# A change to a kernel

A Trainium2 kernel in raw Bass. Each change is traced through the code before it is run; then its result is given, and at the end why.

## The inputs

From the reference program:

~~~python
kernel_name = 'mk_gnn_resnorm_d2_gnn_r8_3ecc0a'
~~~

The reference program's inputs, by name, type and shape:

~~~text
x: float32 [6250, 128]
src: int32 [206250]
dst: int32 [206250]
edge_attr_128: float32 [206250, 128]
edge_attr_16: float32 [206250, 16]
edge_weight1: float32 [206250, 1]
L0_gnn_W_lin: float32 [128, 128]
L0_gnn_W_edge: float32 [128, 16]
L0_gnn_att_src: float32 [1, 4, 32]
L0_gnn_att_dst: float32 [1, 4, 32]
L0_gnn_att_edge: float32 [1, 4, 32]
L0_gnn_bias: float32 [128]
L0_gnn_ln_gamma: float32 [128]
L0_gnn_ln_beta: float32 [128]
L1_gnn_Wq: float32 [128, 128]
L1_gnn_Wk: float32 [128, 128]
L1_gnn_Wv: float32 [128, 128]
~~~

## The kernel

This version passes the check below. Parts that the changes do not touch are left out, as marked.

~~~python
import numpy as np
import concourse.bass as bass
from concourse import mybir
F32 = mybir.dt.float32
BF16 = mybir.dt.bfloat16
I32 = mybir.dt.int32
ALU = mybir.AluOpType
ACT = mybir.ActivationFunctionType
AX = mybir.AxisListType
P = 128
NODES, FEAT = 6250, 128
EDGES = 206250
HEADS0, HEADS1 = 4, 8
EDGE_DIM = 16
GROUP = 8
CHUNK_GROUPS = 12
CHUNK_TILES = GROUP * CHUNK_GROUPS
RUNS = P // HEADS0
RUN = CHUNK_TILES * P // RUNS
RUN_TILES = RUN // P
TILES = -(-EDGES // P)
CHUNKS = -(-TILES // CHUNK_TILES)
# ... lines 23 to 25 left out
LAST_TILES = TILES - (CHUNKS - 1) * CHUNK_TILES
LAST_GROUPS = -(-LAST_TILES // GROUP)
NODE_BLOCKS = -(-(NODES + P) // P)
NODE_ROWS = NODE_BLOCKS * P
MROW = FEAT + HEADS0
XROW = MROW + HEADS0
PARTS = 3
WIN = 42
KWIN = PARTS * WIN
PASS_MUL, PASS_SHIFT = 25, 10
MAX_PASSES = (NODES * PASS_MUL >> PASS_SHIFT) + 1
FIN = 4
FIN_NODES = FIN * P
FIN_LAST = 3
LAST_MUL, LAST_SHIFT = 43, 14
RING_COLS = 2 * CHUNK_TILES * XROW
RAW_TILES = 28
RAW_BATCH = 4
LN_EPS = 1e-5
ROOT_MAGIC = 0x5F3759DF
SLOPE = 0.2
NEG = -1e30
# ... lines 48 to 50 left out
def counter(eng, name):
    reg = eng.alloc_register(name)
    eng.reg_mov(reg, 0)
    return reg
def window_starts(eng, regs, base_row, first_group, pass_no):
    eng.reg_load(regs, base_row[0:1, bass.DynSlice(first_group, len(regs))])
    out = []
    for reg in regs:
        eng.reg_add(reg, reg, pass_no * WIN)
        eng.reg_alu(reg, reg, NODES, op=ALU.min)
        out.append(eng.snap(reg, min_val=0, max_val=NODES))
    return out
def rows_start(eng, reg, fin_row, slot, pass_no, nb):
    eng.reg_load(reg, fin_row[0:1, bass.DynSlice(slot, 1)])
    eng.reg_add(reg, reg, pass_no * (nb * P))
    eng.reg_alu(reg, reg, NODE_ROWS - nb * P, op=ALU.min)
    return eng.snap(reg, min_val=0, max_val=NODE_ROWS - nb * P)
def wait_here(eng, sem, value, gate):
    eng.wait_ge(sem, value)
    eng.sem_inc(gate, 1)
def program(nc, xT, xpad, src_idx0, src_tile, dst_tile, dst_row, dst_runs, base_rep, last_rep, base_row,
            ea_turned, ea, ew, w_linT, w_lin, att, w_edge, att_edge, wqkvT, rows, fin_row, ident, iota, node_of, own_tile, sel, sel_heads, fold,
            out):
    S = nc.alloc_semaphore
    def sb(name, shape, dt=F32):
        return nc.alloc_sbuf_tensor(name, shape, dt).ap()
    x_table = nc.dram_tensor("x_table", [NODE_ROWS, XROW], F32, kind="Internal").ap()
    ai_table = nc.dram_tensor("ai_table", [NODE_ROWS, PARTS, HEADS0], BF16, kind="Internal").ap()
    q_table = nc.dram_tensor("q_table", [NODE_ROWS, PARTS, FEAT], BF16, kind="Internal").ap()
    x1_table = nc.dram_tensor("x1_table", [NODE_ROWS, FEAT], F32, kind="Internal").ap()
    kv_table = nc.dram_tensor("kv_table", [NODE_ROWS, 2 * FEAT], F32, kind="Internal").ap()
# ... lines 82 to 92 left out
    sumT = sb("sumT", [P, NODE_ROWS])
# ... lines 94 to 110 left out
    psum = nc.alloc_psum_tensor("psum", [P, 8 * 512], F32).ap()
    bank = [psum[:, i * 512:(i + 1) * 512] for i in range(8)]
    wide = [psum[:, (4 + 2 * i) * 512:(6 + 2 * i) * 512] for i in range(2)]
    dst_i = ring[:, 0:TILES0].bitcast(I32)
# ... lines 115 to 134 left out
    AI = NODE_BLOCKS * HEADS0
# ... lines 136 to 154 left out
    PIECE_PAIRS = 5
    PIECES = NODE_BLOCKS // (2 * PIECE_PAIRS)
    PIECE_NODES = 2 * PIECE_PAIRS * P
    LOADS = ((0, 1), (1, 3), (3, PIECES))
# ... lines 159 to 163 left out
    def prepare_sync(sp):
        sp.dma_start(idx0[0], src_idx0[0, :, :]).then_inc(first_idx_in, 16)
        for to, of in ((w_lin_sb, w_lin), (att_sb, att), (rhs0[:, 0:FEAT], w_linT), (w_edge_sb, w_edge),
                       (att_edge_sb, att_edge), (own_tile_sb, own_tile)):
            sp.dma_start(to, of).then_inc(weights_in, 16)
        for i, (first, past) in enumerate(LOADS):
            pieces = slice(first * PIECE_NODES, past * PIECE_NODES)
# ... lines 171 to 180 left out
    def prepare_gpsimd(pool):
        pool.wait_ge(first_idx_in, 16)
        for t in range(RAW_TILES):
            pool.indirect_dma_start(raw_rows[t], None, xpad, bass.IndirectOffsetOnAxis(idx0[0][:, t:t + 1], 0))\
                .then_inc(raw_in, 16)
        pool.wait_ge(rows_out, 16 * PIECES)
    def prepare_tensor(pe):
        pe.wait_ge(weights_in, 96)
        pe.matmul(bank[0][:, 0:2 * HEADS0], w_lin_sb, att_sb, start=True, stop=True)
        pe.matmul(bank[1][:, 0:HEADS0], w_edge_sb, att_edge_sb, start=True, stop=True).then_inc(folded, 1)
        pe.wait_ge(folded_sb, 1)
        def piece(i):
            for j in range(PIECE_PAIRS):
                pe.wait_ge(rows_copied, PIECE_PAIRS * i + j + 1)
                pe.wait_ge(ai_made, PIECE_PAIRS * i + j + 1)
                for b in range(2):
                    last = pe.matmul(pair_ps[j][:, b * W0:(b + 1) * W0],
                                     xT_sb[:, i * PIECE_NODES + (2 * j + b) * P:][:, 0:P], rhs0, start=True, stop=True)
                last.then_inc(rows_made, 1)
# ... lines 200 to 203 left out
    def prepare_scalar(act):
        for to, of in ((base_i, base_rep), (last_i, last_rep), (base_sb, base_row), (fin_sb, fin_row), (dst_i, dst_tile)):
            act.dma_start(to, of).then_inc(ints_in, 16)
        for to, of in ((ident_sb, ident), (iota_sb, iota), (sel_sb, sel), (sel_heads_sb, sel_heads), (fold_sb, fold), (node_col, node_of), (rows_sb, rows), (w_sb, wqkvT)):
            act.dma_start(to, of).then_inc(consts_in, 16)
        act.sem_inc(rows_copied, PIECE_PAIRS)
        for i in range(PIECES):
# ... lines 211 to 216 left out
    def prepare_vector(dve):
# ... lines 218 to 221 left out
        dve.wait_ge(folded, 1)
        dve.tensor_copy(rhs0[:, FEAT:W0], bank[0][:, 0:2 * HEADS0]).then_inc(folded_sb, 1)
        dve.tensor_tensor(out=we_att.rearrange("p (t h) -> p t h", h=HEADS0),
                          in0=bank[1][:, 0:HEADS0].unsqueeze(1).to_broadcast([P, GROUP, HEADS0]),
                          in1=own_tile_sb.rearrange("p (t h) -> p t h", h=HEADS0), op=ALU.mult)
        with dve.Fori(0, PIECES) as i:
# ... lines 228 to 235 left out
        for part in range(1, PARTS):
            dve.drain()
            dve.tensor_tensor(out=per_block(ai_rest if part == 1 else ai_all),
                              in0=per_block(ai_all if part == 1 else ai_rest),
                              in1=ai_parts[:, :, part - 1, :], op=ALU.subtract)
            dve.drain()
            last = dve.tensor_copy(ai_parts[:, :, part, :], per_block(ai_rest if part == 1 else ai_all))
        last.then_inc(ai_split, 1)
        dve.wait_ge(consts_in, 128)
# ... lines 245 to 277 left out
    shared = dict(
# ... lines 279 to 283 left out
        rhs0=rhs0, raw_rows=raw_rows, raw_in=raw_in, prologue_over=prologue_over, ahead=ahead, back=back, score=score,
        we_att=we_att, ring=ring, idx0=idx0, idx_all=idx_all, idx0_in=idx0_in, idx1=idx1, work=work, dst_all=dst_all, dst_pair=dst_pair, psum=psum, bank=bank, wide=wide)
    first = layer0(nc, S, sb, shared)
    second = layer1(nc, S, sb, shared)
    with nc.Block() as block:
        @block.sync
        def _(eng):
            prepare_sync(eng)
            first[0](eng)
            second[0](eng)
        @block.gpsimd
        def _(eng):
            prepare_gpsimd(eng)
            first[1](eng)
            second[1](eng)
        @block.tensor
        def _(eng):
            prepare_tensor(eng)
            first[2](eng)
            second[2](eng)
        @block.scalar
        def _(eng):
            prepare_scalar(eng)
            first[3](eng)
            second[3](eng)
        @block.vector
        def _(eng):
            prepare_vector(eng)
            first[4](eng)
            second[4](eng)
def layer0(nc, S, sb, shared):
    k = shared
    GP = GROUP * P
    cut = [0]
    def part(cols):
        cut[0] += cols
        return k["work"][:, cut[0] - cols:cut[0]]
# ... lines 321 to 324 left out
    ROWS = CHUNK_GROUPS * HEADS0
# ... lines 326 to 328 left out
    def again(cols):
        used[0] += cols
        return k["work"][:, used[0] - cols:used[0]]
# ... lines 332 to 345 left out
    half_neg = sb("half_neg", [P, FIN])
    y_ps, z_ps, e_ps = k["bank"][2 + 4][:, 0:FIN_NODES], k["bank"][0], k["bank"][3 + 4]
    dn_ps = e_ps[:, 0:FIN * HEADS0]
    q_ps, kv_ps = k["bank"][0], [k["bank"][4], k["bank"][5]]
    sums_copied = S("sums_copied")
    fin_turned = S("fin_turned")
# ... lines 352 to 376 left out
    score = k["score"]
    iota_pass = k["bank"][3][:, 0:WIN]
    node_at = [k["bank"][3][0:KWIN, 64 + u:65 + u] for u in range(2)]
    ex_ps = k["bank"][3][:, P:P + HEADS0 * CHUNK_TILES].rearrange("p (h t) -> p h t", h=HEADS0)
    ahead_ps = k["bank"][3][:, P:P + RUN]
    edge_change = sb("edge_change", [P, RUN + 1])
    ahead, back = k["ahead"], k["back"]
# ... lines 384 to 387 left out
    x_rows = k["ring"][:, 0:2 * CHUNK_TILES * XROW].rearrange("p (t w) -> p t w", w=XROW)
    scores_ps = k["bank"][0][:, 0:CHUNK_TILES * HEADS0]
    dst_ps = k["wide"][0][0:ROWS, :]
    dst_turned = k["bank"][1][:, 0:GROUP * ROWS]
    runs_ps = k["bank"][1][:, 0:RUN]
    small_ps = k["bank"][2]
    rows_ps = [k["wide"][1][0:WIN, u * 512:u * 512 + MROW] for u in range(2)]
    sum_ps = [k["bank"][1 + u][:, 0:WIN] for u in range(2)]
    den_ps = [k["bank"][1 + u][0:HEADS0, P:P + WIN] for u in range(2)]
    idx_in = k["idx0_in"]
    gathered = [S(f"gathered{i}") for i in range(2)]
# ... lines 399 to 411 left out
    sum_rows_copied = S("sum_rows_copied")
    summed = S("summed")
    sums_added = S("sums_added")
    scores_summed = S("scores_summed")
# ... lines 416 to 433 left out
    HALF = CHUNK_GROUPS // 2
    RAW_STEPS = RAW_TILES // RAW_BATCH
    raw_ps = k["bank"][6]
    raw_made_ps = [k["bank"][bank][:, 0:2 * MROW].rearrange("p (b w) -> p b w", b=2) for bank in (7, 2)]
    STEPS = 5
    run_ends = [ahead[:, RUN - 1:RUN], cols[:, 0:1], cols[:, 1:2]]
# ... lines 440 to 446 left out
        def finish(s, nb=FIN):
            with sp.Fori(0, passes) as r:
                v = sp.snap(fin_visit)
                start = rows_start(sp, fin_reg, k["fin_sb"], s, r, nb)
                sp.wait_ge(x_fin_used, v + 1)
                sp.dma_start(blocks(x_fin, nb), k["xpad"][bass.DynSlice(start, nb * P), :]
                             .rearrange("(b p) f -> p b f", p=P)).then_inc(x_fin_in, 16)
                sp.reg_add(fin_visit, fin_visit, 1)
        def next_indices(s):
            sp.wait_ge(chunk_ready, s)
            sp.dma_start(k["idx_all"][:, bass.DynSlice((s + 1) % 2 * CHUNK_TILES, CHUNK_TILES)],
                         k["src_idx0"][bass.DynSlice(s + 1, 1), :, :].rearrange("o p n -> (o p) n")).then_inc(idx_in, 16)
        def chunk(s):
            sp.wait_ge(runs_used, s + 1)
            sp.dma_start(runs_dst, k["dst_runs"][bass.DynSlice(s, 1), :, :].rearrange("o p n -> (o p) n"))\
              .then_inc(runs_in, 16)
            with sp.Fori(0, passes) as r:
                with sp.Fori(0, HALF // 2) as i:
                    for e in range(2):
                        v = sp.snap(visit)
                        first_group = s * CHUNK_GROUPS + 4 * i + 2 * e
                        sp.wait_ge(ea_used, v + 1)
                        sp.dma_start(ea_pair[e], k["ea_turned"][bass.DynSlice(first_group, 2), :, :]
                                     .rearrange("g p e -> p g e")).then_inc(ea_in[e], 16)
                        starts = window_starts(sp, regs, k["base_sb"], first_group, r)
                        for u in range(2):
                            sp.wait_ge(dst_used, 2 * v + u + 1)
                            sp.dma_start(dst_all[u], k["dst_row"][0:1, bass.DynSlice((first_group + u) * GP, GP)]
                                         .to_broadcast([P, GP])).then_inc(dst_in[u], 16)
                            sp.wait_ge(scores_added, 2 * v + u + 1)
                            sp.dma_start(ai_win[:, bass.DynSlice((4 * i + 2 * e + u) * (ROWS + HEADS0), HEADS0)],
                                         k["ai_table"][bass.DynSlice(starts[u], WIN), :, :].rearrange("n s h -> (n s) h"))\
                              .then_inc(ai_in[u], 16)
                        sp.reg_add(visit, visit, 1)
# ... lines 481 to 488 left out
    def on_gpsimd(pool):
        ALL = 16 * CHUNK_TILES
        RAW = 16 * RAW_TILES
        def follow(t, s):
            if t < 16:
                wait_here(pool, dve_to_pe, STEPS * s - STEPS + (2 if t == 8 else 4), pool_gate)
            elif t == 16:
                wait_here(pool, shifted, s, pool_gate)
# ... lines 497 to 504 left out
        def chunk(h, s, tiles, before, first=False):
            if not first:
                wait_here(pool, idx_in, 16 * s, pool_gate)
                wait_here(pool, rows_released, s + 1, pool_gate)
            for t in range(RAW_TILES if first else 0, tiles):
                if t >= 8 and t % 4 == 0 and not first:
                    follow(t, s)
                pool.indirect_dma_start(x_rows[:, h * CHUNK_TILES + t, :], None, k["x_table"],
                                        bass.IndirectOffsetOnAxis(idx[h][:, t:t + 1], 0))\
                    .then_inc(gathered[h], 16)
                if t == 4 and before is not None:
                    pool.wait_ge(gathered[1 - h], before)
                    pool.sem_inc(chunk_ready, 1)
        chunk(0, 0, CHUNK_TILES, None, True)
        PAIRS = CHUNKS // 2 - 1
# ... lines 520 to 534 left out
    def on_tensor(pe):
# ... lines 536 to 540 left out
        def open_scores():
            for half in range(2):
                pe.matmul(dst_ps[:, half * 512:(half + 1) * 512], zeros[:, 0:ROWS], zeros, start=True, stop=False)
        def edge_scores(d, g):
            e = g // 2 % 2
            pe.wait_ge(ea_in[e], 16 * (d * (HALF // 2) + g // 4 + 1))
            for u in range(2):
                last = pe.matmul(scores_ps[:, (g + u) * GROUP * HEADS0:(g + u + 1) * GROUP * HEADS0],
                                 ea_pair[e][:, u, :], k["we_att"], start=True, stop=True)
            last.then_inc(ea_used, 1)
        def scores_group(d, g):
            pe.wait_ge(onehotT_made, d * CHUNK_GROUPS + g + 1)
            pe.wait_ge(ai_in[g % 2], 16 * (d * HALF + g // 2 + 1))
            for half in range(2):
                last = pe.matmul(dst_ps[:, half * 512:(half + 1) * 512], ai_win[:, g * ROWS:(g + 1) * ROWS],
                                 onehotT[g % 2][:, half * 512:(half + 1) * 512], start=False, stop=False)
            last.then_inc(scores_added, 1)
        def close_scores(s):
            for half in range(2):
                last = pe.matmul(dst_ps[:, half * 512:(half + 1) * 512], zeros[:, 0:ROWS], zeros, start=False, stop=True)
            last.then_inc(scores_summed, 1)
            wait_here(pe, dst_copied, s + 1, pe_gate)
            for t in range(GROUP):
                last = pe.transpose(dst_turned[:, t * ROWS:(t + 1) * ROWS], dst_scores[:, t * P:(t + 1) * P],
                                    k["ident_sb"][0:ROWS, 0:ROWS])
            last.then_inc(dst_score_turned, 1)
        def busy(n):
            for _ in range(n):
                pe.matmul(k["bank"][7][0:ROWS, :], zeros[:, 0:ROWS], zeros, start=True, stop=True)
        def maxima(s, keep_busy=False):
            pe.wait_ge(dve_to_pe, STEPS * s + 1)
# ... lines 572 to 608 left out
        def sums_group(c, g):
            u = g % 2
            pe.wait_ge(msg_made, c + g + 1)
            for t in range(GROUP):
                last = pe.matmul(rows_ps[u], onehot[u][:, t, :], message[u][:, t, :], start=t == 0, stop=t == GROUP - 1)
            last.then_inc(rows_summed, 1)
        def turn_sums(c, g):
            u = g % 2
            wait_here(pe, sum_rows_copied, c + g + 1, pe_gate)
            ident = k["ident_sb"][0:WIN, 0:WIN]
            pe.transpose(sum_ps[u], sum_rows[u][:, 0:FEAT], ident)
            pe.transpose(den_ps[u], sum_rows[u][:, FEAT:MROW], ident).then_inc(summed, 1)
        def turn_slot(v, nb):
            wait_here(pe, sums_copied, v + 1, pe_gate)
# ... lines 623 to 633 left out
        def key_values(half, nb):
            for u in range(min(2, nb - 2 * half)):
                b = 2 * half + u
                last = pe.matmul(kv_ps[half][:, u * 2 * FEAT:(u + 1) * 2 * FEAT], x1T[:, b * P:(b + 1) * P],
                                 k["w_sb"][:, FEAT:], start=True, stop=True)
            last.then_inc(kv_made, 1)
        def query(nb):
            for b in range(nb):
                last = pe.matmul(q_ps[:, b * P:(b + 1) * P], x1T[:, b * P:(b + 1) * P], k["w_sb"][:, 0:FEAT],
                                 start=True, stop=True)
            last.then_inc(q_made, 1)
        def finish(last_slot=False):
            with pe.Fori(0, passes) as r:
                v = pe.snap(fin_visit)
                nb = FIN_LAST if last_slot else FIN
                turn_slot(v, nb)
                if not last_slot:
                    query(nb)
                for half in range(2):
                    key_values(half, nb)
                if last_slot:
                    query(nb)
                pe.reg_add(fin_visit, fin_visit, 1)
# ... lines 657 to 694 left out
    def on_scalar(act):
        def copy_dst_scores(s):
            act.wait_ge(scores_summed, s + 1)
            act.activation(dst_scores, dst_ps, ACT.Copy).then_inc(dst_copied, 1)
        def exponentials(s):
            act.wait_ge(shifted, s + 1)
            act.activation(ahead, back, ACT.Exp)
            act.activation(cols[:, 5:6], cols[:, 4:5], ACT.Exp).then_inc(exp_done, 1)
            act.wait_ge(exT_done, s + 1)
            turned = runs_ps.rearrange("p (t q) -> p q t", t=RUN_TILES)
            act.activation(ex_ps.rearrange("p h (c t) -> p (h c) t", t=RUN_TILES), turned, ACT.Copy).then_inc(ex_copied, 1)
        def raw_tiles():
            for i in range(RAW_STEPS):
                act.wait_ge(raw_turned, i + 1)
                act.activation(x_fin, raw_ps, ACT.Copy).then_inc(raw_copied, 1)
                act.wait_ge(raw_rows_set, i + 1)
                for half, made in enumerate(raw_made_ps):
                    rows = x_rows[:, i * RAW_BATCH + 2 * half:i * RAW_BATCH + 2 * half + 2, :]
                    act.activation(rows[:, :, 0:FEAT], made[:, :, 0:FEAT], ACT.Copy)
                    last = act.activation(rows[:, :, MROW:XROW], made[:, :, FEAT:MROW], ACT.Copy)
                last.then_inc(raw_made, 1)
        def copy_sums(groups):
            with act.Fori(0, passes) as r:
                c = act.snap(c_visit)
                for g in range(groups):
                    act.wait_ge(rows_summed, c + g + 1)
                    act.wait_ge(summed, c + g + 1)
                    act.activation(sum_rows[g % 2], rows_ps[g % 2], ACT.Copy).then_inc(sum_rows_copied, 1)
                act.reg_add(c_visit, c_visit, groups)
# ... lines 724 to 728 left out
        def copy_query(v, nb):
            act.wait_ge(q_made, v + 1)
            act.activation(q_rows[:, 0:nb, 0, :], blocks(q_ps, nb), ACT.Copy).then_inc(q_part_copied, 1)
        def copy_key_values(v, half, nb):
            act.wait_ge(kv_made, 2 * v + half + 1)
            cols = min(2, nb - 2 * half) * 2 * FEAT
            act.activation(kv_rows[:, half * FIN_NODES:half * FIN_NODES + cols], kv_ps[half][:, 0:cols], ACT.Copy)
        def finish_slot(s, r, last_slot):
            nb = FIN_LAST if last_slot else FIN
            nodes = nb * P
            v = act.snap(fin_visit)
# ... lines 740 to 755 left out
            if last_slot:
# ... lines 757 to 764 left out
                copy_query(v, nb)
            else:
                copy_query(v, nb)
                for half in range(2):
# ... lines 769 to 781 left out
        def finish(s, last_slot=False):
            with act.Fori(0, passes) as r:
                finish_slot(s, r, last_slot)
# ... lines 785 to 795 left out
    def on_vector(dve):
# ... lines 797 to 803 left out
        before = dve.alloc_register("dve_base_before0")
# ... lines 805 to 810 left out
        for credit, n in ((rows_released, 2), (ea_used, 2), (dst_used, 2), (scores_added, 2), (runs_used, 1),
                          (summed, 2), (x_fin_used, 1), (fin_written, 1), (q_part_copied, 1)):
            dve.sem_inc(credit, n)
        def first_pass():
            dve.drain()
            dve.tensor_copy(k["node_pass"], k["node_col"])
            dve.tensor_copy(iota_pass, k["iota_sb"])
            dve.drain()
        def next_pass():
            dve.drain()
            for numbers in (k["node_pass"], iota_pass):
                dve.tensor_scalar(numbers, numbers, float(WIN), None, ALU.add)
            dve.drain()
        def scores_onehot(u, v, group):
            dve.tensor_scalar(node_at[u], k["node_pass"][0:KWIN, :], k["base_f"][0:KWIN, bass.DynSlice(group, 1)],
                              None, ALU.add)
            dve.drain()
            dve.wait_ge(dst_in[u], 16 * (v + 1))
            dve.wait_ge(scores_added, 2 * v + u + 1)
            dve.tensor_tensor(out=onehotT[u], in0=dst_all[u][0:KWIN, :], in1=node_at[u].to_broadcast([KWIN, GP]),
                              op=ALU.is_equal).then_inc(onehotT_made, 1)
            dve.drain().then_inc(dst_used, 1)
# ... lines 833 to 909 left out
        def make(u, s, tile):
            dve.tensor_tensor(out=onehot[u], in0=iota_pass.unsqueeze(1).to_broadcast([P, GROUP, WIN]),
                              in1=k["drel"][:, bass.DynSlice(s * CHUNK_TILES + tile, GROUP)].unsqueeze(2)
                              .to_broadcast([P, GROUP, WIN]), op=ALU.is_equal)
            dve.tensor_tensor(
                out=message[u].rearrange("p t (f h) -> p t f h", h=HEADS0),
                in0=x_rows[:, bass.DynSlice((s % 2) * CHUNK_TILES + tile, GROUP), 0:MROW]
                .rearrange("p t (f h) -> p t f h", h=HEADS0),
                in1=ex_ps[:, :, bass.DynSlice(tile, GROUP)].rearrange("p h t -> p t h").unsqueeze(2)
                .to_broadcast([P, GROUP, MROW // HEADS0, HEADS0]),
                op=ALU.mult).then_inc(msg_made, 1)
        def add(u, start, group):
            dve.wait_ge(summed, group + 3)
            for sums, part in ((k["sumT"], sum_ps[u]), (k["denT"], den_ps[u])):
                window = sums[:, bass.DynSlice(start, WIN)]
                last = dve.tensor_tensor(out=window, in0=window, in1=part, op=ALU.add)
            last.then_inc(sums_added, 1)
        def roots(nth, times, by_pool):
            if not by_pool:
                inverse_root(dve, rstd[nth], mv[nth][:, :, 1], newton)
                return
            dve.tensor_scalar(rstd[nth][:, 0:FIN_LAST], mv[nth][:, 0:FIN_LAST, 1], LN_EPS, None, ALU.add).then_inc(var_made, 1)
            wait_here(dve, root_made, times, dve_gate)
        def finish(s, by_pool=False):
            nb = FIN_LAST if by_pool else FIN
            nodes = nb * P
            y, z = blocks(y_ps, nb), blocks(z_ps, nb)
            bias, gamma, beta = (k["rows_sb"][:, i * FEAT:(i + 1) * FEAT].unsqueeze(1).to_broadcast([P, nb, FEAT])
                                 for i in range(3))
            with dve.Fori(0, passes) as r:
                v = dve.snap(fin_visit)
                wait_here(dve, fin_turned, v + 1, dve_gate)
                dve.tensor_scalar(rden[:, 0:nb * HEADS0], dn_ps[:, 0:nb * HEADS0], 1e-16, None, ALU.add)
                dve.drain()
                dve.reciprocal(rden[:, 0:nb * HEADS0], rden[:, 0:nb * HEADS0])
                dve.drain()
                dve.tensor_tensor(out=z.rearrange("p b (h d) -> p b h d", h=HEADS0),
                                  in0=y.rearrange("p b (d h) -> p b h d", h=HEADS0),
                                  in1=rden[:, 0:nb * HEADS0].rearrange("p (b h) -> p b h", h=HEADS0).unsqueeze(3)
                                  .to_broadcast([P, nb, HEADS0, FEAT // HEADS0]), op=ALU.mult)
                dve.drain()
                dve.wait_ge(x_fin_in, 16 * (v + 1))
                dve.tensor_tensor(out=z_ps[:, 0:nodes], in0=z_ps[:, 0:nodes], in1=x_fin[:, 0:nodes], op=ALU.add)
                dve.drain()
                dve.tensor_tensor(out=z, in0=z, in1=bias, op=ALU.add)
                dve.drain()
                spread(dve, z, stats[0], mv[0], nb)
                roots(0, 2 * r + 1, by_pool)
                for b in range(nb):
                    dve.tensor_scalar(z[:, b, :], z[:, b, :], mv[0][:, b, 0:1], rstd[0][:, b:b + 1],
                                      ALU.subtract, ALU.mult)
                dve.drain()
                dve.tensor_tensor(out=z, in0=z, in1=gamma, op=ALU.mult)
                dve.drain()
                dve.tensor_tensor(out=z, in0=z, in1=beta, op=ALU.add).then_inc(affine_made, 1)
                wait_here(dve, fin_written, v + 1, dve_gate)
                dve.wait_ge(exp_made, v + 1)
                dve.scalar_tensor_tensor(out=x1s[:, 0:nodes], in0=e_ps[:, 0:nodes], scalar=1.0, in1=x_less[:, 0:nodes], op0=ALU.min, op1=ALU.add)\
                   .then_inc(x_fin_used, 1)
                dve.drain()
                dve.scalar_tensor_tensor(out=x1s[:, 0:nodes], in0=z_ps[:, 0:nodes], scalar=0.0, in1=x1s[:, 0:nodes], op0=ALU.max, op1=ALU.add)
                dve.drain()
                spread(dve, blocks(x1s, nb), stats[1], mv[1], nb)
                roots(1, 2 * r + 2, by_pool)
                dve.scalar_tensor_tensor(out=shift[:, 0:nb], in0=mv[1][:, 0:nb, 0], scalar=-1.0, in1=rstd[1][:, 0:nb], op0=ALU.mult, op1=ALU.mult)\
                   .then_inc(second_made, 1)
                wait_here(dve, q_part_copied, v + 2, dve_gate)
                dve.tensor_tensor(out=blocks(q_ps, nb), in0=blocks(q_ps, nb), in1=q_rows[:, 0:nb, 0, :], op=ALU.subtract)
                dve.drain()
                dve.tensor_copy(q_rows[:, 0:nb, 1, :], blocks(q_ps, nb))
                dve.drain()
                dve.tensor_tensor(out=q_rows[:, 0:nb, 2, :], in0=blocks(q_ps, nb), in1=q_rows[:, 0:nb, 1, :], op=ALU.subtract)\
                   .then_inc(q_split, 1)
                dve.reg_add(fin_visit, fin_visit, 1)
# ... lines 984 to 1046 left out
    shared.update(half_neg=half_neg, kv_out=kv_out, kv_last_out=kv_last_out, first_over=first_over)
    return on_sync, on_gpsimd, on_tensor, on_scalar, on_vector
def spread(dve, y, stats, mv, count):
    for b in range(count):
        dve.bn_stats(stats[:, b, :], y[:, b, :])
    dve.drain()
    for b in range(count):
        dve.bn_aggr(mv[:, b, :], stats[:, b, :])
    dve.drain()
# ... lines 1056 to 1072 left out
def layer1(nc, S, sb, shared):
    k = shared
    GP = GROUP * P
    PAIR_TILES = 2 * GROUP
    BUFS = 3
    PAIRS = GROUPS1 // 2
    CHUNK_PAIRS = CHUNK_GROUPS // 2
    TAIL_PAIRS = PAIRS - CHUNK_PAIRS * (CHUNKS - 1)
    LAST_PAIR_TILES = TILES - (PAIRS - 1) * PAIR_TILES
    LAST_TILES_OF = (GROUP, LAST_PAIR_TILES - GROUP)
    assert PAIRS * 2 == GROUPS1 and 0 < LAST_TILES_OF[1] <= GROUP and CHUNK_PAIRS % (2 * BUFS) == 0 and 2 < TAIL_PAIRS <= CHUNK_PAIRS
    cut = [0]
    def part(cols):
        cut[0] += cols
        return k["ring"][:, cut[0] - cols:cut[0]]
    tiles3 = lambda t: t.rearrange("p (t n) -> p t n", t=PAIR_TILES)
    kv = [tiles3(part(4 * GP)) for _ in range(BUFS)]
    w = [part(2 * GP) for _ in range(2)]
    q_win = [[part(FEAT // 2).bitcast(BF16)[0:KWIN, :] for _ in range(2)] for _ in range(2)]
    prod = part(2 * GP)
    message = [tiles3(part(2 * GP)) for _ in range(2)]
    iota_pass = k["bank"][1][:, 0:WIN]
    node_at = k["bank"][1][0:KWIN, 64:66]
    alpha = k["bank"][1][:, P:P + PAIR_TILES * HEADS1]
    idx = k["idx1"]
    edge_w = part(GROUPS1 * GROUP)
    blocks = lambda t, nb=FIN: t.rearrange("p (b f) -> p b f", b=FIN)[:, 0:nb, :]
    x1_fin, sT, o = (part(FIN_NODES) for _ in range(3))
    stats = part(6 * FIN).rearrange("p (b w) -> p b w", b=FIN)
    mv = part(2 * FIN).rearrange("p (b w) -> p b w", b=FIN)
    rstd, shift, newton = part(FIN), part(FIN), part(2 * FIN)
    assert cut[0] <= RING_COLS
    y_ps = k["bank"][0][:, 0:FIN_NODES]
    GW = PAIR_TILES * WIN
    onehot = [tiles3(k["work"][:, u * GW:(u + 1) * GW]) for u in range(2)]
    onehotT = k["work"][:, 2 * GW:2 * GW + GP].bitcast(BF16)[0:KWIN, :]
    assert 2 * GW + GP <= 5 * GP
    dst_pair = k["dst_pair"]
    sum_ps = [k["bank"][2 + u][:, 0:WIN] for u in range(2)]
    last_sum_ps = k["bank"][0][:, 0:WIN]
    q_ps = k["psum"][:, 4 * 512:8 * 512]
    by_group = lambda t: t.rearrange("p (u c) -> p u c", u=2)
    edge_w_in = S("edge_w_in")
    idx_in = S("idx1_in")
    x1_in = S("x1_in")
    kv_in = [S(f"kv_in{i}") for i in range(BUFS)]
    last_kv_in = [S(f"last_kv_in{u}") for u in range(2)]
    last_made = S("last_made")
    last_summed = S("last_summed")
    w_in = [S(f"w1_in{i}") for i in range(2)]
    q_in = [S(f"q_in{i}") for i in range(2)]
    dst_in = S("dst1_in")
    onehotT_made = S("onehot1T_made")
    q_spread = S("q_spread")
    q_used = S("q_used")
    msg_made = S("msg1_made")
    summed = S("summed1")
    added = S("added1")
    base_moved = S("base_moved")
    x1_used = S("x1_used")
    sums_copied = S("sums1_copied")
    fin_turned = S("fin1_turned")
    root_made = S("root1_made")
    var_made = S("var1_made")
    pool_root_made = S("pool_root1_made")
    rows_made = S("rows1_made")
    written = S("written")
    pe_gate = S("pe1_gate")
    act_gate = S("act1_gate")
    dve_gate = S("dve1_gate")
    pool_gate = S("pool1_gate")
    sp_gate = S("sp1_gate")
    MSG_CREDIT = BUFS
    def on_sync(sp):
# ... lines 1147 to 1150 left out
        def chunk(c, pairs):
            sp.reg_load(regs[:2 * pairs], k["base_sb"][0:1, bass.DynSlice(CHUNK_GROUPS * c, 2 * pairs)])
            for i in range(pairs):
                e = i % 2
                first_group = CHUNK_GROUPS * c + 2 * i
                turn = sp.snap(due)
                sp.wait_ge(onehotT_made, turn)
                sp.dma_start(dst_pair, k["dst_row"][0:1, bass.DynSlice(first_group * GP, 2 * GP)]
                             .to_broadcast([P, 2 * GP])).then_inc(dst_in, 16)
                sp.wait_ge(q_spread, turn)
                for u in range(2):
                    start = sp.snap(regs[2 * i + u], min_val=0, max_val=NODES)
                    sp.dma_start(q_win[e][u], k["q_table"][bass.DynSlice(start, WIN), :, :].rearrange("n s f -> (n s) f"))\
                      .then_inc(q_in[e], 16)
                sp.wait_ge(q_used, turn)
                sp.dma_start(by_group(w[e]), k["ea"][bass.DynSlice(first_group, 2), :, :].rearrange("g p n -> p g n"))\
                  .then_inc(w_in[e], 16)
                sp.reg_add(due, due, 1)
# ... lines 1169 to 1177 left out
    def on_gpsimd(pool):
# ... lines 1179 to 1181 left out
        SUMS_DUE = 12
        def pair(p):
            n = pool.snap(done)
            wait_here(pool, msg_made, n + p + MSG_CREDIT - BUFS + 1, pool_gate)
            for t in range(PAIR_TILES):
                if t == SUMS_DUE:
                    wait_here(pool, summed, n + p + 2, pool_gate)
                tile = p * PAIR_TILES + t
                if tile >= TILES:
                    continue
                if tile == CHUNK_TILES:
                    pool.wait_ge(idx_in, 16)
                index = k["idx0"][1] if tile < CHUNK_TILES else idx
                pool.indirect_dma_start(kv[p % BUFS][:, t, :], None, k["kv_table"][0:NODES + WIN, :],
                                        bass.IndirectOffsetOnAxis(index[:, tile:tile + 1], 0))\
                    .then_inc(last_kv_in[t // GROUP] if p == PAIRS - 1 else kv_in[p % BUFS], 16)
        wait_here(pool, k["kv_out"], passes * (16 * CHUNKS), pool_gate)
        wait_here(pool, k["kv_last_out"], passes * 16, pool_gate)
        with pool.Fori(0, passes) as r:
            wait_here(pool, msg_made, pool.snap(done) + MSG_CREDIT, pool_gate)
            for p in range(PAIRS):
                pair(p)
            pool.reg_add(done, done, PAIRS)
            with pool.Fori(0, passes) as again:
                wait_here(pool, var_made, pool.snap(last_visit) + 1, pool_gate)
                root = rstd[:, 0:FIN_LAST]
                pool.tensor_tensor(out=root, in0=root, in1=k["half_neg"][:, 0:FIN_LAST], op=ALU.pow).then_inc(pool_root_made, 1)
                pool.reg_add(last_visit, last_visit, 1)
    def on_tensor(pe):
        passes = pe.value_load(k["passes_sb"][0:1, 0:1], min_val=1, max_val=MAX_PASSES)
        done = counter(pe, "pe_pairs1")
        fin_visit = counter(pe, "pe_fin_visit1")
        def spread(e):
            for u in range(2):
                for t in range(GROUP):
                    at = u * GP + t * P
                    last = pe.matmul(q_ps[:, at:at + P], onehotT[:, at:at + P], q_win[e][u], start=True, stop=True)
            last.then_inc(q_spread, 1)
        def sums(n, e):
            pe.wait_ge(msg_made, n + MSG_CREDIT + 1)
            for u in range(2):
                for t in range(GROUP):
                    last = pe.matmul(sum_ps[u], message[e][:, u * GROUP + t, :], onehot[e][:, u * GROUP + t, :],
                                     start=t == 0, stop=t == GROUP - 1)
            last.then_inc(summed, 1)
        def last_sums(n, e, r):
            wait_here(pe, rows_made, pe.snap(fin_visit) + 1, pe_gate)
            pe.wait_ge(last_made, r + 1)
            for u in range(2):
                if u:
                    pe.wait_ge(msg_made, n + MSG_CREDIT + 1)
                to = last_sum_ps if u == 0 else sum_ps[1]
                for t in range(LAST_TILES_OF[u]):
                    last = pe.matmul(to, message[e][:, u * GROUP + t, :], onehot[e][:, u * GROUP + t, :],
                                     start=t == 0, stop=t == LAST_TILES_OF[u] - 1)
                last.then_inc(last_summed if u == 0 else summed, 1)
        def finish(nb=FIN):
            with pe.Fori(0, passes) as r:
                v = pe.snap(fin_visit)
                wait_here(pe, rows_made, v + 1, pe_gate)
                wait_here(pe, sums_copied, v + 1, pe_gate)
                for b in range(nb):
                    last = pe.transpose(y_ps[:, b * P:(b + 1) * P], sT[:, b * P:(b + 1) * P], k["ident_sb"])
                last.then_inc(fin_turned, 1)
                pe.reg_add(fin_visit, fin_visit, 1)
        def chunk(pairs, slot_due, last_chunk=False, r=None):
            n = pe.snap(done)
            for i in range(pairs):
                if not last_chunk or i + 1 < pairs:
                    pe.wait_ge(q_used, n + i + 3)
                    spread((i + 1) % 2)
                if slot_due and i == 0:
                    finish()
                if last_chunk and i + 1 == pairs:
                    last_sums(n + i, i % 2, r)
                else:
                    sums(n + i, i % 2)
            pe.reg_add(done, done, pairs)
        with pe.Fori(0, passes) as r:
            wait_here(pe, onehotT_made, pe.snap(done) + 2, pe_gate)
            spread(0)
            chunk(CHUNK_PAIRS, False)
            with pe.Fori(1, CHUNKS - 1) as c:
                chunk(CHUNK_PAIRS, True)
            chunk(TAIL_PAIRS, True, True, r)
            finish(FIN_LAST)
    def on_scalar(act):
# ... lines 1269 to 1275 left out
        def finish(s, due, nb=FIN):
            with act.Fori(0, passes) as r:
                v = act.snap(fin_visit)
                start = rows_start(act, fin_reg, k["fin_sb"], s, r, nb)
                rows_of = lambda table: table[bass.DynSlice(start, nb * P), :].rearrange("(b p) f -> p b f", p=P)
                act.wait_ge(x1_used, v + 1)
                act.dma_start(blocks(x1_fin, nb), rows_of(k["x1_table"])).then_inc(x1_in, 16)
                wait_here(act, added, act.snap(done) + due, act_gate)
                act.wait_ge(fin_turned, v + 1)
                act.activation(sT[:, 0:nb * P], k["sumT"][:, bass.DynSlice(start, nb * P)], ACT.Copy).then_inc(sums_copied, 1)
                wait_here(act, written, 16 * (v + 1), act_gate)
                act.wait_ge(root_made, v + 1)
                for b in range(nb):
                    last = act.activation(o[:, b * FEAT:(b + 1) * FEAT], y_ps[:, b * FEAT:(b + 1) * FEAT], ACT.Identity,
                                          bias=shift[:, b:b + 1], scale=rstd[:, b:b + 1])
                last.then_inc(rows_made, 1)
                act.drain()
                act.dma_start(rows_of(k["out"]), blocks(o, nb)).then_inc(written, 16)
                act.reg_add(fin_visit, fin_visit, 1)
# ... lines 1295 to 1300 left out
    def on_vector(dve):
# ... lines 1302 to 1309 left out
        regs = [dve.alloc_register(f"dve_base1{u}") for u in range(CHUNK_GROUPS)]
        held = [dve.alloc_register(f"dve_base_before1{u}") for u in range(2)]
        for credit, n in ((onehotT_made, 1), (q_spread, 2), (q_used, 2), (msg_made, MSG_CREDIT), (summed, 3), (base_moved, 1)):
            dve.sem_inc(credit, n)
        dve.memset(k["sumT"], 0.0)
# ... lines 1315 to 1319 left out
        def make_node_at(group):
            dve.tensor_scalar(node_at, k["base_f"][0:KWIN, bass.DynSlice(group, 2)], k["node_pass"][0:KWIN, :], None, ALU.add)
        def make_onehotT(e, uses, spread_due):
            dve.reg_add(dst_due, dst_due, 16)
            dve.wait_ge(dst_in, dve.snap(dst_due))
            if spread_due is not None:
                dve.wait_ge(q_spread, spread_due)
            dve.wait_ge(q_in[e], 32 * (uses + 1))
            dve.tensor_tensor(out=by_group(onehotT), in0=by_group(dst_pair)[0:KWIN, :, :],
                              in1=node_at.unsqueeze(2).to_broadcast([KWIN, 2, GP]), op=ALU.is_equal).then_inc(onehotT_made, 1)
        def make_onehot(e, group):
            dve.tensor_tensor(out=onehot[e], in0=iota_pass.unsqueeze(1).to_broadcast([P, PAIR_TILES, WIN]),
                              in1=k["drel"][:, bass.DynSlice(group * GROUP, PAIR_TILES)].unsqueeze(2)
                              .to_broadcast([P, PAIR_TILES, WIN]), op=ALU.is_equal)
        def add(sums_of, reg):
            window = k["sumT"][:, bass.DynSlice(dve.snap(reg, min_val=0, max_val=NODES), WIN)]
            return dve.tensor_tensor(out=window, in0=window, in1=sums_of, op=ALU.add)
        def last_pair(e, buf, group, uses, turn, r, sums_of):
            for u in range(2):
                n = LAST_TILES_OF[u]
                tiles = slice(u * GROUP, u * GROUP + n)
                cols = slice(u * GP, u * GP + n * P)
                heads = slice(u * GROUP * HEADS1, (u * GROUP + n) * HEADS1)
                by_tile = alpha[:, heads].rearrange("p (t h) -> p t h", h=HEADS1)
                dve.wait_ge(last_kv_in[u], 16 * n * (r + 1))
                if u == 0:
                    dve.wait_ge(q_spread, turn)
                dve.tensor_tensor(out=tiles3(q_ps)[:, tiles, :], in0=tiles3(q_ps)[:, tiles, :], in1=kv[buf][:, tiles, 0:FEAT], op=ALU.mult)
                dve.drain()
                if u == 0:
                    dve.wait_ge(w_in[e], 16 * (uses + 1))
                    dve.tensor_tensor(out=prod[:, cols], in0=q_ps[:, cols], in1=w[e][:, cols], op=ALU.mult)
                else:
                    dve.tensor_tensor(out=prod[:, cols], in0=q_ps[:, cols], in1=w[e][:, cols], op=ALU.mult).then_inc(q_used, 1)
                dve.drain()
                dve.tensor_reduce(out=alpha[:, heads], in_=prod[:, cols].rearrange("p (t d) -> p t d", d=FEAT // HEADS1), axis=AX.X, op=ALU.add)
                dve.drain()
                dve.scalar_tensor_tensor(
                    out=by_tile, in0=by_tile, scalar=(FEAT // HEADS1) ** -0.5,
                    in1=edge_w[:, bass.DynSlice((group + u) * GROUP, n)].unsqueeze(2).to_broadcast([P, n, HEADS1]),
                    op0=ALU.mult, op1=ALU.mult)
                dve.drain()
                dve.tensor_tensor(
                    out=message[e][:, tiles, :].rearrange("p t (h d) -> p t h d", h=HEADS1),
                    in0=kv[buf][:, tiles, FEAT:].rearrange("p t (h d) -> p t h d", h=HEADS1),
                    in1=by_tile.unsqueeze(3).to_broadcast([P, n, HEADS1, FEAT // HEADS1]),
                    op=ALU.mult).then_inc(last_made if u == 0 else msg_made, 1)
                if u == 0:
                    dve.wait_ge(summed, turn)
                    add(sum_ps[0], sums_of[0])
                    dve.drain()
                    add(sum_ps[1], sums_of[1]).then_inc(added, 1)
            dve.reg_add(due, due, 1)
        def finish(last_slot=False):
            nb = FIN_LAST if last_slot else FIN
            nodes = nb * P
            with dve.Fori(0, passes) as r:
                v = dve.snap(fin_visit)
                v_last = dve.snap(last_visit)
                wait_here(dve, x1_in, 16 * (v + 1), dve_gate)
                wait_here(dve, fin_turned, v + 2, dve_gate)
                dve.tensor_tensor(out=y_ps[:, 0:nodes], in0=y_ps[:, 0:nodes], in1=x1_fin[:, 0:nodes], op=ALU.add)\
                   .then_inc(x1_used, 1)
                dve.drain()
                spread(dve, blocks(y_ps, nb), stats, mv, nb)
                if last_slot:
                    dve.tensor_scalar(rstd[:, 0:nb], mv[:, 0:nb, 1], LN_EPS, None, ALU.add).then_inc(var_made, 1)
                    wait_here(dve, pool_root_made, v_last + 1, dve_gate)
                    dve.reg_add(last_visit, last_visit, 1)
                else:
                    inverse_root(dve, rstd, mv[:, :, 1], newton)
                dve.scalar_tensor_tensor(out=shift[:, 0:nb], in0=mv[:, 0:nb, 0], scalar=-1.0, in1=rstd[:, 0:nb], op0=ALU.mult, op1=ALU.mult)\
                   .then_inc(root_made, 1)
                dve.reg_add(fin_visit, fin_visit, 1)
        def chunk(c, pairs, r, first_chunk=False, last_chunk=False):
            dve.reg_load(regs[:2 * pairs], k["base_sb"][0:1, bass.DynSlice(CHUNK_GROUPS * c, 2 * pairs)])
            long_uses, short_uses = (dve.snap(reg) for reg in kv_uses)
            even_odd = [dve.snap(reg) for reg in w_uses]
            for i in range(pairs):
                e, buf = i % 2, i % BUFS
                group = CHUNK_GROUPS * c + 2 * i
                sums_of = held if i == 0 else regs[2 * i - 2:2 * i]
                adding = not (first_chunk and i == 0)
                turn = dve.snap(due)
                if last_chunk and i == pairs - 1:
                    last_pair(e, buf, group, even_odd[e] + i // 2, turn, r, sums_of)
                    continue
                dve.wait_ge(kv_in[buf], 16 * PAIR_TILES * ((long_uses if buf == 0 else short_uses) + i // BUFS + 1))
                dve.wait_ge(q_spread, turn)
                dve.tensor_tensor(out=tiles3(q_ps), in0=tiles3(q_ps), in1=kv[buf][:, :, 0:FEAT], op=ALU.mult)
                if adding:
                    dve.wait_ge(summed, turn)
                    add(sum_ps[0], sums_of[0])
                dve.drain()
                dve.wait_ge(w_in[e], 16 * (even_odd[e] + i // 2 + 1))
                dve.tensor_tensor(out=prod, in0=q_ps, in1=w[e], op=ALU.mult).then_inc(q_used, 1)
                if adding:
                    add(sum_ps[1], sums_of[1]).then_inc(added, 1)
                dve.drain()
                dve.tensor_reduce(out=alpha, in_=prod.rearrange("p (t d) -> p t d", d=FEAT // HEADS1), axis=AX.X, op=ALU.add)
                if not last_chunk or i + 2 < pairs:
                    make_node_at(group + 4)
                dve.drain()
                by_tile = alpha.rearrange("p (t h) -> p t h", h=HEADS1)
                dve.scalar_tensor_tensor(
                    out=by_tile, in0=by_tile, scalar=(FEAT // HEADS1) ** -0.5,
                    in1=edge_w[:, bass.DynSlice(group * GROUP, PAIR_TILES)].unsqueeze(2).to_broadcast([P, PAIR_TILES, HEADS1]),
                    op0=ALU.mult, op1=ALU.mult)
                if not last_chunk or i + 1 < pairs:
                    make_onehot(1 - e, group + 2)
                dve.drain()
                dve.tensor_tensor(
                    out=message[e].rearrange("p t (h d) -> p t h d", h=HEADS1),
                    in0=kv[buf][:, :, FEAT:].rearrange("p t (h d) -> p t h d", h=HEADS1),
                    in1=by_tile.unsqueeze(3).to_broadcast([P, PAIR_TILES, HEADS1, FEAT // HEADS1]),
                    op=ALU.mult).then_inc(msg_made, 1)
                dve.reg_add(due, due, 1)
                if not last_chunk or i + 2 < pairs:
                    make_onehotT(e, even_odd[e] + i // 2 + 1, dve.snap(due))
                if i == 0 and not first_chunk:
                    finish()
            for u in range(2):
                dve.reg_mov(held[u], regs[2 * pairs - 2 + u])
            dve.reg_add(kv_uses[0], kv_uses[0], -(-pairs // BUFS))
            dve.reg_add(kv_uses[1], kv_uses[1], pairs // BUFS)
            for e in range(2):
                dve.reg_add(w_uses[e], w_uses[e], (pairs + 1 - e) // 2)
        with dve.Fori(0, passes) as r:
            before = [dve.snap(reg) for reg in w_uses]
            make_node_at(0)
            make_onehot(0, 0)
            dve.drain()
            make_onehotT(0, before[0], None)
            dve.drain()
            make_node_at(2)
            dve.drain()
            make_onehotT(1, before[1], dve.snap(due))
            chunk(0, CHUNK_PAIRS, r, first_chunk=True)
            with dve.Fori(1, CHUNKS - 1) as c:
                chunk(c, CHUNK_PAIRS, r)
            chunk(CHUNKS - 1, TAIL_PAIRS, r, last_chunk=True)
            dve.wait_ge(last_summed, r + 1)
            add(last_sum_ps, held[0])
            dve.drain()
            dve.wait_ge(summed, dve.snap(due))
            add(sum_ps[1], held[1]).then_inc(added, 1)
            finish(True)
            dve.drain()
            for numbers in (k["node_pass"], iota_pass):
                dve.tensor_scalar(numbers, numbers, float(WIN), None, ALU.add)
            dve.tensor_scalar(k["base_sb"], k["base_sb"], WIN, NODES, ALU.add, ALU.min).then_inc(base_moved, 1)
            dve.drain()
    return on_sync, on_gpsimd, on_tensor, on_scalar, on_vector
def kernel(x, src, dst, edge_attr_128, edge_attr_16, edge_weight1, L0_gnn_W_lin, L0_gnn_W_edge,
           L0_gnn_att_src, L0_gnn_att_dst, L0_gnn_att_edge, L0_gnn_bias, L0_gnn_ln_gamma, L0_gnn_ln_beta,
           L1_gnn_Wq, L1_gnn_Wk, L1_gnn_Wv):
    import concourse.bacc as bacc
    from concourse.bass_utils import run_bass_kernel_spmd
    f32, i32 = np.float32, np.int32
    x = np.asarray(x)
    src, dst = np.asarray(src).astype(i32), np.asarray(dst).astype(i32)
    slots = TILES0 * P
    turned = lambda v: v.reshape(CHUNKS, CHUNK_TILES, P).transpose(0, 2, 1)
    src_p = np.concatenate([src, np.zeros(slots - EDGES, i32)])
    dst_p = np.concatenate([dst, np.full(slots - EDGES, NODES, i32)])
    slots1 = GROUPS1 * GROUP * P
    ea = np.concatenate([np.asarray(edge_attr_128), np.zeros((slots1 - EDGES, FEAT), f32)])
    ea16 = np.concatenate([np.asarray(edge_attr_16), np.zeros((slots - EDGES, EDGE_DIM), f32)])
    ew = np.concatenate([np.asarray(edge_weight1)[:, 0], np.zeros(slots1 - EDGES, f32)])
    xpad = np.concatenate([x, np.zeros((NODE_ROWS - NODES, FEAT), f32)])
    per_chunk = dst_p.reshape(CHUNKS, RUNS, RUN)
    around = np.concatenate([np.array([-1], i32), dst_p, np.array([-1], i32)])
    runs = np.stack([around[n * RUN:n * RUN + RUN + 2] for n in range(CHUNKS * RUNS)])
    dst_runs = np.tile(runs.reshape(CHUNKS, 1, RUNS, RUN + 2), (1, HEADS0, 1, 1)).reshape(CHUNKS, P, RUN + 2)
    group_ends = dst_p.reshape(GROUPS0, GROUP * P)
    def by_head(vector):
        v = np.asarray(vector).reshape(HEADS0, -1)
        m = np.zeros((HEADS0, v.shape[1], HEADS0), f32)
        for h in range(HEADS0):
            m[h, :, h] = v[h]
        return m.reshape(-1, HEADS0)
    sel4 = np.zeros((P, HEADS0), f32)
    sel4[np.arange(HEADS0) * RUNS, np.arange(HEADS0)] = 1
    arrays = {
# ... lines 1504 to 1516 left out
        "w_edge": np.tile(np.asarray(L0_gnn_W_edge), (1, GROUP)), "att_edge": by_head(L0_gnn_att_edge),
# ... lines 1518 to 1525 left out
        "sel": np.tile(sel4, (1, FEAT // HEADS0)),
# ... lines 1527 to 1531 left out
    args = {name: nc.dram_tensor(f"{name}_dram", list(a.shape), mybir.dt.from_np(a.dtype), kind="ExternalInput").ap()
            for name, a in arrays.items()}
    args["out"] = nc.dram_tensor("out_dram", [NODE_ROWS, FEAT], F32, kind="ExternalOutput").ap()
# ... lines 1535 to 1538 left out
~~~

## The check

Each version is built for the chip and then run in the instruction-level simulator with its race detector on. The run must end, and the outputs must be finite and agree with the reference within bounds. A version can fail by a data race, a semaphore race, a deadlock, NaN or inf, wrong values, a read of memory that it has not written, or a refusal by the build. The simulator fills memory that was never written with NaN and refuses most reads of bytes that still belong to an earlier tile. The race detector takes semaphore waits and drains, with what follows from them, as order. Queue order serves between TensorE's matmuls and transposes, except in the row-tile case below; on another engine it does not order a compute instruction's write after an earlier compute instruction's read, whatever the distance. It also counts as data races, when nothing orders them, two engines on one PSUM bank and 32-partition quadrant, reads included; two matmuls from different row tiles of one tiling mode into one bank and quadrant; and two Pool instructions in which different Q7 cores both read or both write the same 16 partitions, the cores being counted from each operand's start partition. A wait on an engine's compute instruction covers its earlier compute instructions. Most reads of SBUF or PSUM bytes last written under another tensor's name are refused, padding included.

## Change 1, to the kernel above

~~~diff
--- before.py
+++ after.py
@@ -1109,7 +1109,7 @@
     assert 2 * GW + GP <= 5 * GP
     dst_pair = k["dst_pair"]
     sum_ps = [k["bank"][2 + u][:, 0:WIN] for u in range(2)]
-    last_sum_ps = k["bank"][0][:, 0:WIN]
+    last_sum_ps = [k["bank"][bank][:, 0:WIN] for bank in (0, 4)]
     q_ps = k["psum"][:, 4 * 512:8 * 512]
     by_group = lambda t: t.rearrange("p (u c) -> p u c", u=2)
     edge_w_in = S("edge_w_in")
@@ -1230,7 +1230,7 @@
             for u in range(2):
                 if u:
                     pe.wait_ge(msg_made, n + MSG_CREDIT + 1)
-                to = last_sum_ps if u == 0 else sum_ps[1]
+                to = last_sum_ps[u]
                 for t in range(LAST_TILES_OF[u]):
                     last = pe.matmul(to, message[e][:, u * GROUP + t, :], onehot[e][:, u * GROUP + t, :],
                                      start=t == 0, stop=t == LAST_TILES_OF[u] - 1)
@@ -1364,11 +1364,10 @@
                     in0=kv[buf][:, tiles, FEAT:].rearrange("p t (h d) -> p t h d", h=HEADS1),
                     in1=by_tile.unsqueeze(3).to_broadcast([P, n, HEADS1, FEAT // HEADS1]),
                     op=ALU.mult).then_inc(last_made if u == 0 else msg_made, 1)
-                if u == 0:
-                    dve.wait_ge(summed, turn)
-                    add(sum_ps[0], sums_of[0])
-                    dve.drain()
-                    add(sum_ps[1], sums_of[1]).then_inc(added, 1)
+            dve.wait_ge(summed, turn)
+            add(sum_ps[0], sums_of[0])
+            dve.drain()
+            add(sum_ps[1], sums_of[1]).then_inc(added, 1)
             dve.reg_add(due, due, 1)
         def finish(last_slot=False):
             nb = FIN_LAST if last_slot else FIN
@@ -1459,10 +1458,10 @@
                 chunk(c, CHUNK_PAIRS, r)
             chunk(CHUNKS - 1, TAIL_PAIRS, r, last_chunk=True)
             dve.wait_ge(last_summed, r + 1)
-            add(last_sum_ps, held[0])
+            add(last_sum_ps[0], held[0])
             dve.drain()
             dve.wait_ge(summed, dve.snap(due))
-            add(sum_ps[1], held[1]).then_inc(added, 1)
+            add(last_sum_ps[1], held[1]).then_inc(added, 1)
             finish(True)
             dve.drain()
             for numbers in (k["node_pass"], iota_pass):
~~~

### Trace

1. The hunks in order.
 - Hunk 1: `last_sum_ps` changes from one view (bank 0, columns 0:42) to a list over banks 0 and 4. Bank 4 is also the first bank of `q_ps`.
 - Hunk 2: `last_sums` on TensorE writes `last_sum_ps[u]`, so u = 1 goes to bank 4 instead of `sum_ps[1]` (bank 3).
 - Hunk 3: in `last_pair`, the block that waits on `summed`, adds `sum_ps[0]`, drains, adds `sum_ps[1]` and increments `added` moves from the middle (u = 0) to after the u loop.
 - Hunk 4: after the last chunk, the final adds read `last_sum_ps[0]` and `last_sum_ps[1]`.

2. Sizes. TILES = ceil(206250/128) = 1612, CHUNK_TILES = 96, CHUNKS = 17. GROUPS1 is defined in omitted lines, but the final pair must hold what remains: 1612 = 100·16 + 12, so PAIRS = 101, TAIL_PAIRS = 101 − 96 = 5 and LAST_TILES_OF = (8, 4). The last pair has i = 4 and e = 0. Its u = 0 half uses `q_ps` columns 0:1024 (banks 4 and 5) and its u = 1 half uses columns 1024:1536 (bank 6).

3. Hunk 1, operand legality. Bank 4 columns 0:42 are 168 bytes of fp32 in a single bank, across 128 partitions. TensorE may write PSUM and VectorE may read it. The add has one PSUM input (`in1`) and one SBUF input, which is legal. Both views come from the same `psum` tensor, so no other tensor's name is involved. This closes.

4. Hunk 2, does the write into bank 4 meet a VectorE access to `q_ps`? VectorE reads banks 4 and 5 for u = 0 in the multiply by `kv` and in `prod[:, cols]`, both before the u = 1 half. TensorE's u = 1 matmuls stand behind `pe.wait_ge(msg_made, n + MSG_CREDIT + 1)`, met by the u = 1 message multiply: `.then_inc(last_made if u == 0 else msg_made, 1)`. A wait on an engine's compute instruction covers its earlier compute instructions, so all `q_ps` accesses are behind it. The wait closes the bank conflict.

5. Does the u = 1 matmul destroy query rows still needed? In `chunk` the guard `if not last_chunk or i + 1 < pairs` issues no spread at i = 4, so bank 4 holds the final pair's rows, which step 4 shows are consumed. The Trainium skill (PSUM) states that a first matmul clears the written-bits of the whole bank on its quadrants. Every spread matmul has `start=True, stop=True`, so no open group in bank 4 is lost.

6. Next use of bank 4. In the next pass `spread(0)` follows `wait_here(pe, onehotT_made, pe.snap(done) + 2, pe_gate)`. VectorE's read in `add(last_sum_ps[1], held[1])` comes before `finish(True)`, a drain, and only then the next `make_onehotT`. The read of bank 4 is therefore ordered before the overwrite.

7. During the u = 0 sums TensorE writes bank 0 while VectorE works in bank 6 and bank 1 (`alpha`). During the u = 1 sums TensorE writes bank 4 while VectorE adds from banks 2 and 3. These are different banks. Bank 0 is free at that time through `wait_here(pe, rows_made, pe.snap(fin_visit) + 1, pe_gate)`. No collision here.

8. Hunk 3, data of the previous pair. `sum_ps[0]` and `sum_ps[1]` hold pair 99's sums until VectorE reads them late. `last_sums` no longer touches bank 3, so the later read still sees pair 99. The next writer is `sums` in the next pass, behind `msg_made` from later VectorE work. The values are preserved.

9. Semaphores. `dve.wait_ge(summed, turn)` may now run after the u = 1 matmuls have already added one more. All increments after the credit come from TensorE in order, and the threshold `turn` still names pair 99's. The end wait `dve.wait_ge(summed, dve.snap(due))` still asks for one more. `added` still gets one increment in `last_pair` and one at the end. Can a cycle arise? TensorE waits for `last_made` and `msg_made`, both of which VectorE now issues before its wait on `summed`. Pair 99's sums need only the preceding message. No deadlock.

10. Removed neighbours of the moved block. Before the change, after `add(sum_ps[1], sums_of[1])` came the whole u = 1 half, with three `dve.drain()` lines. Only then came `add(last_sum_ps, held[0])`. After the change the VectorE sequence is:
 - `dve.wait_ge(summed, turn)`
 - `add(sum_ps[0], sums_of[0])`
 - `dve.drain()`
 - `add(sum_ps[1], sums_of[1]).then_inc(added, 1)`
 - `dve.reg_add(due, due, 1)`, then the register moves and adds at the end of `chunk`
 - `dve.wait_ge(last_summed, r + 1)`
 - `add(last_sum_ps[0], held[0])`

 Does anything order the second `sumT` add before the third? No drain stands between them.

11. Does the `last_summed` wait supply the order indirectly? TensorE increments it after its u = 0 matmuls, which wait for `rows_made` and `last_made`. `last_made` comes from the u = 0 message multiply, issued before the moved adds. `rows_made` at that point comes from the preceding slot's finish. Neither follows from the add of `sum_ps[1]`. The `added` increment of this add is awaited on ScalarE in `finish`, and VectorE waits on nothing derived from it before the next add. Register operations do not order data either.

12. Do the two adds touch the same columns? Each is `dve.tensor_tensor(out=window, in0=window, ...)` on 42 columns of `sumT`. The first uses `sums_of[1]` = regs[7], the start of group 199. The second uses `held[0]` = regs[8], group 200, set by `dve.reg_mov(held[u], regs[2 * pairs - 2 + u])`. A group holds 1024 edges. At 206250/6250 = 33 edges per node it spans about 31 nodes of the destination order, so consecutive window starts lie about 31 apart while windows are 42 wide. About 11 columns are shared. The array that fills `base_row` is in omitted lines, but windows this wide over dst-grouped edges make the overlap expected.

13. The third add thus reads and writes columns that the second has just written, on VectorE. The Trainium skill (VectorE perf modes) says its automatic pipeline flush does not make a same-engine read-after-write safe and reports stale tails. The check takes only drains and semaphore waits as order on this engine. This is an unordered read and write of `sumT`.

14. Hunk 4, the remainder. `dve.drain()` stands between the adds of `last_sum_ps[0]` and `last_sum_ps[1]`, and `added` follows the latter, so that pair is ordered.

15. Weighing. Bank 4, the counts and the operands hold. The one fault is the missing drain between `add(sum_ps[1], sums_of[1])` and `add(last_sum_ps[0], held[0])`, present in the first pass on every schedule where the windows overlap. The forecast is a data race on `sumT`, reported before any comparison of values.

Verdict before the run: it fails with a data race (chance of passing: 6 in 100).

### Result

The version failed with a data race.

~~~text
RaceCondition: Single-core race (core 0)
READ(sumT) without proper synchronization with prior op WRITE(sumT) which is DVE instruction #4251, but this READ is only synchronized with DVE instructions through #4250.
Prior Instruction I-13069 : DVE TensorTensor out=[dt.float32@sumT_set:R[DVE_tmp_13072][[6400, 128], [1, 42]]] in=[dt.float32@sumT_set:R[DVE_tmp_13072][[6400, 128], [1, 42]], dt.float32@psum_set+1536:[[4096, 128], [1, 42]]] op=AluOpType.add  update:S[added1]++1
Current Instruction I-13084 : DVE TensorTensor out=[dt.float32@sumT_set:R[DVE_tmp_13087][[6400, 128], [1, 42]]] in=[dt.float32@sumT_set:R[DVE_tmp_13087][[6400, 128], [1, 42]], dt.float32@psum_set:[[4096, 128], [1, 42]]] op=AluOpType.add 
~~~

## Trying a fix

Steps 10 to 13 found it: I-13069, reading `psum_set+1536` (bank 3), is the `sum_ps[1]` add, #4251; I-13084, reading bank 0, is the `last_sum_ps[0]` add, ordered only through #4250. A drain between them is needed; the final sequence is the only place lacking one.

~~~diff
--- before.py
+++ after.py
@@ -1458,4 +1458,5 @@
                 chunk(c, CHUNK_PAIRS, r)
             chunk(CHUNKS - 1, TAIL_PAIRS, r, last_chunk=True)
+            dve.drain()
             dve.wait_ge(last_summed, r + 1)
             add(last_sum_ps[0], held[0])
~~~

The drain completes the `sum_ps[1]` add before the bank 0 add reads `sumT`; the later adds already have their drain. It changes no count and no space, and waits on no other engine. The remaining risk is a fault hidden behind the first: `summed` may now rise for the last half before VectorE's wait, but that increment follows the counted ones in TensorE order. Bank 4 is consumed by then, so a pass is likely. Chance of passing: 90 in 100.

The patched version passed the check.

The pass confirms that the one drain orders the two adds and that no further fault shows in the simulator; the patched version was not run on a chip. The patch cures the fault and keeps the whole change. It gives up only the freedom of the two adds to overlap, which is the fault itself. Directly after the `last_summed` wait, or after the moved adds in `last_pair`, the drain would serve as well.

## Why change 1 failed

The deciding rule is the check's: on VectorE a drain or a semaphore wait must order a read after an earlier write of the same bytes. Before the change, the `dve.drain()` lines of the `u = 1` half stood between these adds.

A chip may be harmed where the windows overlap: the Trainium skill (VectorE perf modes) reports stale tails where one vector instruction directly follows another. Chip behaviour: not run.

The trace in hindsight. The forecast was right. Steps 10 and 11 decided it: they list the new sequence and show that no wait derives from the bank 3 add.

One count is false. Step 10 says "with three `dve.drain()` lines"; the `u = 1` half has four, after the `kv` multiply, the `w` multiply, the reduce and the scaling.

Step 12's starts about 31 columns apart rest on the left-out fill of `base_row` and an assumed edge order. Its indices regs[7] and regs[8] recount correctly.

The patched version's pass, with one added drain, also supports steps 4 to 9 on bank 4 and the semaphores in the simulator.

To carry over. When a block of vector accumulations moves past other work, check which drains used to stand between its last write and the next read of the same buffer, and whether any wait left between them follows from that write.
